# A change to a kernel

A Trainium2 kernel in raw Bass. Each change is traced through the code before it is run; then its result is given, and at the end why.

## The inputs

From the reference program:

~~~python
kernel_name = 'mk_flamingo_gated_d1_seqx_r8_a8e2fe'
~~~

The reference program's inputs, by name, type and shape:

~~~text
x: float32 [4, 256, 256]
ctx_2048: float32 [4, 256, 256]
g_xattn: float32 [1]
g_ffn: float32 [1]
L0_xattn_ln_w: float32 [256]
L0_xattn_ln_b: float32 [256]
L0_xattn_wq: float32 [2048, 256]
L0_xattn_wq_scale: float32 []
L0_xattn_q_in_scale: float32 [256]
L0_xattn_wqx: float32 [2048, 256]
L0_xattn_wqx_scale: float32 []
L0_xattn_qx_in_scale: float32 [256]
L0_xattn_wk: float32 [1024, 256]
L0_xattn_wk_scale: float32 []
L0_xattn_k_in_scale: float32 [256]
L0_xattn_wv: float32 [1024, 256]
L0_xattn_wv_scale: float32 []
L0_xattn_v_in_scale: float32 [256]
L0_xattn_w_kv_x: float32 [2048, 256]
L0_xattn_qln_w: float32 [128]
L0_xattn_qln_b: float32 [128]
L0_xattn_kln_w: float32 [128]
L0_xattn_kln_b: float32 [128]
L0_xattn_qxln_w: float32 [128]
L0_xattn_qxln_b: float32 [128]
L0_xattn_kxln_w: float32 [128]
L0_xattn_kxln_b: float32 [128]
L0_xattn_wproj: float32 [256, 4096]
L0_xattn_proj_w_scale: float32 []
L0_xattn_proj_in_scale: float32 []
L0_xattn_proj_smooth: float32 [4096]
L0_ffn_gate_w: float32 [64, 256]
L0_ffn_gate_up_proj: float32 [64, 256, 192]
L0_ffn_down_proj: float32 [64, 96, 256]
L0_ffn_shared_gate_w: float32 [192, 256]
L0_ffn_shared_up_w: float32 [192, 256]
L0_ffn_shared_down_w: float32 [256, 192]
~~~

## The kernel

This version passes the check below. Parts that the changes do not touch are left out, as marked.

~~~python
import concourse.bass as bass
from concourse import mybir
from contextlib import ExitStack
def flamingo_kernel(nc: bass.Bass, t: dict, out: bass.AP):
    F32 = mybir.dt.float32
    F32R = mybir.dt.float32r
    BF16 = mybir.dt.bfloat16
    U16 = mybir.dt.uint16
    ALU = mybir.AluOpType
    ACT = mybir.ActivationFunctionType
    AX = mybir.AxisListType
    P = 128
    NB, SEQ, H = t["x"].shape
# ... lines 14 to 16 left out
    T = NB * SEQ
    NT = T // P
# ... lines 19 to 23 left out
    I = I2 // 2
    SI = t["L0_ffn_shared_gate_w"].shape[0]
    K = 6
    CAP = 64
    NPAIR = E // 2
    RING = 4
    VRING = 5
    XW = H + E + 2
# ... lines 32 to 38 left out
    with ctx:
        def sb(name, shape, dt=F32, of=attn_mem):
            return of.enter_context(nc.sbuf_tensor(name, shape, dt))
        def sem(name):
            return ctx.enter_context(nc.semaphore(name))
# ... lines 44 to 50 left out
        gate = sb("gate", [P, 4], of=ctx)
        x_sb = sb("x_sb", [P, NT, H], of=ctx)
# ... lines 53 to 94 left out
        stat = q_tok[:, 0, 0:6 * NT].rearrange("p (n k) -> p n k", k=6)
        mv = q_tok[:, 0, 6 * NT:8 * NT].rearrange("p (n k) -> p n k", k=2)
        rs8 = q_tok[:, 0, 8 * NT:9 * NT]
# ... lines 98 to 107 left out
        def sm(name, shape, dt=F32):
            return sb(name, shape, dt, of=ctx)
        xs = sm("xs", [P, NT, XW])
        gateT = sm("gateT", [P, HC, E])
        nlmax = sm("nlmax", [P, NT])
        lsum = sm("lsum", [P, NT])
        lrec = sm("lrec", [P, NT])
        hxT = sm("hxT", [P, HC, T])
        w_up_b = sm("w_up_b", [P, 2, 2, HC, I2])
        w_down_b = sm("w_down_b", [I, 2, 2, H])
        w_up = [w_up_a[:, 0], w_up_a[:, 1], w_up_b[:, 0], w_up_b[:, 1]]
        w_down = [w_down_a[:, 0], w_down_a[:, 1], w_down_b[:, 0], w_down_b[:, 1]]
        sguT = sm("sguT", [P, HC, 2 * SI])
        sdT = sm("sdT", [SI // 2, 2, H])
        sg_act = sm("sg_act", [P, 2, SI])
        s_up = sm("s_up", [P, 2, SI])
        s_act = sm("s_act", [P, 2, SI])
        s_actT = sm("s_actT", [SI // 2, 2, 2, P])
        lsh = sm("lsh", [P, NT, E])
        lexp = sm("lexp", [P, NT, E])
        top8 = sm("top8", [P, NT, 8])
        marked = sm("marked", [P, NT, E + 2])
        mask = sm("mask", [P, NT // 2, 2, E])
        iota_t = sm("iota_t", [P, T])
        from_end = sm("from_end", [P, T // 2])
        rank = sm("rank", [P, T // 2])
        cand = sm("cand", [P, 2 * CAP])
        firsts = sm("firsts", [E, CAP])
        tok = sm("tok", [E, CAP])
        pick = sm("pick", [E, 2, NPAIR])
        tok_slot = sm("tok_slot", [P, NPAIR])
        idx_all = sm("idx_all", [P, NPAIR], mybir.dt.uint32)
        idx_cur = sm("idx_cur", [P, RING], mybir.dt.uint32)
        zero_row = sm("zero_row", [1, XW])
        gx = sm("gx", [P, RING, XW])
        gxT = sm("gxT", [P, 2, HC, P])
        w_slot = sm("w_slot", [P, RING])
        silu_g = sm("silu_g", [P, I])
        hid = sm("hid", [P, I])
# ... lines 147 to 152 stand in the diff
        vec_loaded = sem("vec_loaded")
        scal_loaded = sem("scal_loaded")
        x_loaded = [sem(f"x_loaded{b}") for b in range(NB)]
        ctx_loaded = sem("ctx_loaded")
        w_loaded = [sem("w_loaded0"), sem("w_loaded1")]
        wq0_loaded = sem("wq0_loaded")
# ... lines 159 to 166 left out
        pool_turn = sem("pool_turn")
# ... lines 168 to 201 left out
        gate_ready = sem("gate_ready")
# ... lines 203 to 205 left out
        wx_loaded = [sem(f"wx_loaded{i}") for i in range(RING)]
# ... lines 207 to 225 left out
        slots_done = sem("slots_done")
        idx_ready = sem("idx_ready")
# ... lines 228 to 233 left out
        idx_copied = sem("idx_copied")
        gx_loaded = [sem(f"gx_loaded{i}") for i in range(RING)]
        gxT_filled = sem("gxT_filled")
        gxT_ready = sem("gxT_ready")
        w_slot_ready = sem("w_slot_ready")
        up_done = sem("up_done")
        silu_ready = sem("silu_ready")
        hid_ready = sem("hid_ready")
        hidT_filled = sem("hidT_filled")
        hidT_ready = sem("hidT_ready")
# ... lines 244 to 249 stand in the diff
        NSUB = G * NB
        NU = NSUB // 2
        MAXLAG = 2
        KV_ORDER = [(0, 0), (1, 0), (0, 1), (1, 1)]
        class Sub:
# ... lines 255 to 293 left out
            return names
        FILL_AT = {name: i for i, name in enumerate(all_fills())}
        class Fill:
            def __init__(self, *name):
                i = FILL_AT[name]
                self.bank, self.filled, self.free, self.drained = i % 2, i + 1, i // 2, i // 2 + 1
# ... lines 300 to 306 stand in the diff
            before = it * (RING - len(SCATTERED))
            return before + (u if kind == "last" or u < 0 else sum(v not in SCATTERED for v in range(u)))
        NIT = NPAIR // RING
        F_BANK = [0, 1, 0, 0, 0]
        block = ctx.enter_context(nc.Block())
        def qk_parts(x):
# ... lines 313 to 325 left out
        def _(sp):
            def load_x(b):
                sp.dma_start(x_sb[:, TPB * b:TPB * (b + 1), :], t["x"][b, :, :].rearrange("(n p) h -> p n h", p=P)
# ... lines 329 to 331 left out
            sp.wait_ge(rows_clear, 1)
            load_vectors(sp, VECTORS[:7])
            load_x(2)
            load_x(3)
            def load_rows(dst, name, row, n, done):
                sp.dma_start(dst, t[name][row:row + n * D, :].rearrange("(r p) h -> p r h", p=P)).then_inc(done, 16)
# ... lines 338 to 344 left out
            def load_wp(g):
                for ty in range(NTYPE):
                    sp.dma_start(wp_raw[:, :, ty, :],
                                 t["L0_xattn_wproj"][:, bass.ds(g * (HPG * D) + ty * G * HPG * D, HPG * D)]
                                 .rearrange("(o p) d -> p o d", p=P)).then_inc(wp_loaded, 16)
            def load_pair(i, u):
                sp.dma_start(w_up[u].rearrange("p e c j -> p (e c) j"),
                             t["L0_ffn_gate_up_proj"][bass.ds(i * 2, 2), :, :].rearrange("e (c p) j -> p (e c) j", p=P)
                             ).then_inc(wx_loaded[u], 16)
                sp.dma_start(w_down[u],
                             t["L0_ffn_down_proj"][bass.ds(i * 2, 2), :, :].rearrange("e i h -> i e h")
                             ).then_inc(wx_loaded[u], 16)
            load_kv(0, 0)
            sp.dma_start(ctx_raw, t["ctx_2048"].rearrange("b (n p) h -> p (b n) h", p=P)).then_inc(ctx_loaded, 16)
            load_kv(0, 1)
            load_wq(0, wq0_raw, wq0_loaded)
            sp.wait_ge(aux_filled, Fill("KV", 1, 1, 0).filled)
            load_wq(1, w_raw[:, 4:8, :], w_loaded[1])
            load_kv(1, 0)
            sp.wait_ge(aux_filled, Fill("WQ", 1, 0).filled)
            for u in range(2):
                load_pair(u, u)
            sp.wait_ge(xq_ready, NB - 1)
            load_wp(0)
            for j in range(G // 2):
                if j > 0:
                    sp.wait_ge(aux_filled, Fill("KV", 1, 0, j).filled)
                    load_wq(2 * j, w_raw[:, 0:4, :], w_loaded[0])
                    sp.wait_ge(aux_filled, Fill("KV", 1, 1, j).filled)
                    load_wq(2 * j + 1, w_raw[:, 4:8, :], w_loaded[1])
                    if j + 1 < G // 2:
                        sp.wait_ge(aux_filled, Fill("WQ", 1, 2 * j).filled)
                        load_kv(j + 1, 0)
                sp.wait_ge(aux_filled, Fill("WQ", 1, 2 * j + 1).filled)
                if j + 1 < G // 2:
                    load_kv(j + 1, 1)
                else:
                    sp.dma_start(gate_raw, t["L0_ffn_gate_w"]).then_inc(raw_loaded, 16)
                    for i, name in enumerate(("L0_ffn_shared_gate_w", "L0_ffn_shared_up_w")):
                        sp.dma_start(shared_raw[:, 2 * i:2 * i + 2, :], t[name].rearrange("(a p) h -> p a h", a=2)
                                     ).then_inc(raw_loaded, 16)
                    sp.dma_start(sdown_raw, t["L0_ffn_shared_down_w"].rearrange("(o p) i -> p o i", p=P)
                                 ).then_inc(raw_loaded, 16)
                sp.wait_ge(aux_filled, Fill("WP", 1, 2 * j).filled)
                load_wp(2 * j + 1)
                sp.wait_ge(aux_filled, Fill("WP", 1, 2 * j + 1).filled)
                if j + 1 < G // 2:
                    load_wp(2 * j + 2)
            sp.wait_ge(qk_normed, 2 * NSUB)
            for u in range(2, RING):
# ... lines 395 to 400 stand in the diff
            with sp.Fori(1, NIT) as it:
# ... lines 402 to 407 stand in the diff
                sp.dma_start(out_v[:, n:n + 2, :], x_sb[:, n:n + 2, :]).then_inc(out_stored, 16)
            sp.wait_ge(out_stored, 16 * (NT // 2))
        @block.gpsimd
        def _(pool):
            nc.gpsimd.memset(vec_rows[:, :], 0.0).then_inc(rows_clear, 1)
            nc.gpsimd.memset(ident[:, :], 0.0).then_inc(memset_done, 1)
# ... lines 414 to 416 left out
            for m, fill in ((ident, 1.0), (center, 1.0 - 1.0 / D)):
                nc.gpsimd.affine_select(out=m[:, :], in_=m[:, :], compare_op=ALU.not_equal, fill=fill,
                                        base=0, pattern=[[-1, P]], channel_multiplier=1).then_inc(const_ready, 1)
            def ln_rstd(b):
                pool.wait_ge(var8_ready, b + 1)
                nt = slice(TPB * b, TPB * (b + 1))
# ... lines 423 to 431 left out
            def rstd_of(seq, last, w):
                at = slice(0, 4) if w == 4 else slice(4, 12)
                pool.wait_ge(ss_ready, seq + 1)
                pool.sem_inc(pool_turn, 1)
                nc.gpsimd.tensor_scalar(var8[:, at], ss[:, at], 1.0 / D, EPS, ALU.mult, ALU.add
                                        ).then_inc(pool_chain, 1)
                pool.wait_ge(pool_chain, seq + 1)
                wait(pool, qk_normed, last + 1)
# ... lines 440 to 445 left out
            def p_norm(s, r):
                pool.wait_ge(rsum_ready, s.m + (r + 1))
                pool.sem_inc(pool_turn, 1)
                for st in range(TPB):
                    ins = nc.gpsimd.tensor_scalar(p_sb[:, r, st, :], p_sb[:, r, st, :], rsum[:, r, st:st + 1], 1.0,
                                                  ALU.mult, ALU.mult)
                ins.then_inc(p_ready, 1)
            def round_cat(s, ty):
                pool.wait_ge(magic_ready, s.a * 2 + (ty + 1))
                nc.gpsimd.tensor_tensor(yc_bf[:, ty, :], yc_bf[:, ty, :], mg_bf[:, ty, :], ALU.add
# ... lines 456 to 459 left out
            def f_pow(b):
                pool.wait_ge(f_var_ready, b + 1)
                nt = slice(TPB * b, TPB * (b + 1))
# ... lines 463 to 466 left out
            for i in range(NSUB + MAXLAG):
# ... lines 468 to 485 left out
                    f_pow(0)
                if i == NSUB - 1:
                    f_pow(1)
                if i == NSUB:
                    pool.wait_ge(qk_normed, 2 * NSUB)
                    nc.gpsimd.memset(xs[:, :, H + E:], -1.0).then_inc(fillers_ready, 1)
# ... lines 492 to 497 stand in the diff
            pool.wait_ge(f_const_clear, 1)
            nc.gpsimd.affine_select(out=pick[:, :, :], in_=pick[:, :, :], compare_op=ALU.not_equal, fill=1.0,
                                    base=0, pattern=[[-1, 2], [-2, NPAIR]], channel_multiplier=1
                                    ).then_inc(f_const_ready, 1)
            nc.gpsimd.iota(iota_t[:, :], pattern=[[1, T]], base=0, channel_multiplier=0,
                           allow_small_or_imprecise_dtypes=True).then_inc(f_const_ready, 1)
            def shared_mult(n):
                pool.wait_ge(shared_silu_ready, n + 1)
                wait(pool, shared_T_filled, n - 1)
                nc.gpsimd.tensor_tensor(s_act[:, n % 2, :], s_up[:, n % 2, :], sg_act[:, n % 2, :],
                                        ALU.mult).then_inc(shared_act_ready, 1)
            for n in range(NT):
# ... lines 510 to 536 stand in the diff
                act.wait_ge(ctxT_filled, i + 1)
                nc.scalar.activation(ctxT[:, 0, i // 2, (i % 2) * 512:(i % 2 + 1) * 512],
                                     pT_ps[:, i % 2, :, :].rearrange("p a b -> p (a b)"), ACT.Copy
                                     ).then_inc(ctxhi_ready, 1)
            def ln_out(b):
                act.wait_ge(vec_ready, 1)
# ... lines 543 to 547 left out
            def quant_y(b):
                act.wait_ge(yT_ready, b + 1)
                wait(act, xq_ready, b - 1)
# ... lines 551 to 583 left out
            nc.scalar.activation(gate[:, 3:4], minus_half[:, 0:1], ACT.Identity)
# ... lines 585 to 605 left out
            def squares_kv(n, t):
                seq = kv_seq(n, t)
                act.wait_ge(proj_done, seq + 1)
                wait(act, ss_ready, seq)
                nc.scalar.activation(sq[:, 0:4 * D].rearrange("p (a b) -> p a b", a=2), proj_ps[:, :, 0:2 * D],
                                     ACT.Square).then_inc(sq_ready, 1)
            def squares_q(s):
                seq = q_seq(s.a)
                act.wait_ge(proj_done, seq + 1)
                wait(act, ss_ready, seq)
# ... lines 616 to 625 left out
            def evac_Tq(s, ty):
# ... lines 627 to 630 left out
                wait(act, qk_lo_ready["TX" if ty == 0 else "TQ"], s.a + ty)
# ... lines 632 to 635 left out
            def evac_Tk(n, ty):
# ... lines 637 to 640 left out
                wait(act, qk_lo_ready["TKx" if ty == 0 else "TKs"], n + ty)
# ... lines 642 to 645 left out
            def q_hi(s, ty):
# ... lines 647 to 649 left out
                wait(act, s_ready, s.m - (0 if ty else 2))
                full, (hi, lo) = qk_parts(x)
                nc.scalar.activation(hi, full, ACT.Copy).then_inc(qk_hi_ready[x], 1)
            def k_hi(n, ty):
# ... lines 654 to 656 left out
                wait(act, s_ready, 8 * n - (0 if ty else 2))
                full, (hi, lo) = qk_parts(x)
                nc.scalar.activation(hi, full, ACT.Copy).then_inc(qk_hi_ready[x], 1)
            def exps(s, r):
                act.wait_ge(max_ready, s.m + (r + 1))
                wait(act, pT_filled, s.m + (r - 3))
# ... lines 663 to 667 left out
            def y_of(s, ty):
# ... lines 669 to 672 left out
                wait(act, magic_ready, s.a * 2 + (ty - 1))
# ... lines 674 to 679 left out
            def shared_T(n):
                act.wait_ge(shared_T_filled, n + 1)
                nc.scalar.activation(s_actT[:, n % 2, :, :].rearrange("p a s -> p (a s)"),
                                     work_ps[0:SI // 2, 3, 0:2 * P], ACT.Copy).then_inc(shared_T_ready, 1)
# ... lines 684 to 697 left out
            for i in range(NSUB + MAXLAG):
# ... lines 699 to 711 left out
                if i == 2:
                    act.wait_ge(scal_loaded, 16 * len(SCALARS))
                    nc.scalar.activation(gate[:, 0:1], scal[:, 6:7], ACT.Tanh).then_inc(gate_ready, 1)
                    nc.scalar.activation(gate[:, 2:3], scal[:, 7:8], ACT.Tanh).then_inc(gate_ready, 1)
# ... lines 716 to 741 left out
            nc.scalar.activation(lexp[:, 0:NT // 2, :], lsh[:, 0:NT // 2, :], ACT.Exp).then_inc(lexp_ready, 1)
            evac_fT(3)
            act.wait_ge(x1_ready, NT)
            for i, (dst, src) in enumerate((
                    (sguT[:, 0, :], work_ps[:, 1, 0:2 * SI]), (sguT[:, 1, :], work_ps[:, 2, 0:2 * SI]),
                    (sdT[:, :, :].rearrange("p a h -> p (a h)"), work_ps[0:SI // 2, 3, :]))):
# ... lines 748 to 751 left out
            nc.scalar.activation(lexp[:, NT // 2:, :], lsh[:, NT // 2:, :], ACT.Exp).then_inc(lexp_ready, 1)
            for n in range(NT):
                act.wait_ge(shared_up_done, n + 1)
                wait(act, shared_act_ready, n - 1)
                nc.scalar.activation(s_up[:, n % 2, :], work_ps[:, 1 + n % 2, SI:2 * SI], ACT.Copy)
                nc.scalar.activation(sg_act[:, n % 2, :], work_ps[:, 1 + n % 2, 0:SI], ACT.Silu
# ... lines 758 to 760 left out
            shared_T(NT - 1)
            def eo_hi(it, u, kind):
                i = it * RING + u
                act.wait_ge(down_done, i + 1)
                wait(act, combined, kept(it, u, kind))
                nc.scalar.activation(eo[:, 0, :], work_ps[:, 3, 0:H], ACT.Copy, scale=w_slot[:, u:u + 1]
                                     ).then_inc(eo_hi_ready, 1)
            def evac_gxT(i, u):
                act.wait_ge(gxT_filled, i + 1)
                wait(act, up_done, i - 1)
                nc.scalar.activation(gxT[:, u % 2, :, :].rearrange("p c s -> p (c s)"), work_ps[:, 0, 0:HC * P],
                                     ACT.Copy).then_inc(gxT_ready, 1)
            def silus(i):
                act.wait_ge(up_done, i + 1)
                wait(act, hid_ready, i)
                nc.scalar.activation(silu_g[:, :], work_ps[:, 1, 0:I], ACT.Silu).then_inc(silu_ready, 1)
            def pairs(it, kind):
                for u in range(RING):
                    i = it * RING + u
                    if not (kind == "last" and u == RING - 1):
# ... lines 781 to 787 stand in the diff
            pairs(0, "first")
            with act.Fori(1, NIT - 1) as it:
                pairs(it, "mid")
            pairs(NIT - 1, "last")
        @block.vector
        def _(dve):
            chain = [0]
            def link(ins):
                chain[0] += 1
                ins.then_inc(dve_chain, 1)
                dve.wait_ge(dve_chain, chain[0])
            def ln_stats(b):
                tiles = range(TPB * b, TPB * (b + 1))
                dve.wait_ge(x_loaded[b], 16)
                for n in tiles:
                    ins = nc.vector.bn_stats(stat[:, n, :], x_sb[:, n, :])
                link(ins)
                for n in tiles:
                    ins = nc.vector.bn_aggr(mv[:, n, :], stat[:, n, :])
                link(ins)
                nt = slice(TPB * b, TPB * (b + 1))
                nc.vector.tensor_scalar(mv[:, nt, 1], mv[:, nt, 1], 1.0 + EPS, EPS * EPS, ALU.mult, ALU.add
                                        ).then_inc(var8_ready, 1)
            def ln_norm(b):
                dve.wait_ge(rstd8_ready, b + 1)
                for n in range(TPB * b, TPB * (b + 1)):
                    ins = nc.vector.tensor_scalar(h_sb[:, n, :], x_sb[:, n, :], mv[:, n, 0:1], rs8[:, n:n + 1],
                                                  ALU.subtract, ALU.mult)
                ins.then_inc(h_ready, 1)
            def vectors():
                dve.wait_ge(vec_filled, 1)
                link(nc.vector.tensor_copy(vec[:, :], proj_ps[:, 0, 0:52]))
                link(nc.vector.tensor_scalar(vec[:, QW:QW + 4], vec[:, QW:QW + 4], SM_SCALE, None, ALU.mult))
                nc.vector.reciprocal(rvec[:, INS:INS + 8], vec[:, INS:INS + 8])
                nc.vector.reciprocal(rvec[:, SMO:SMO + 32], vec[:, SMO:SMO + 32]).then_inc(vec_ready, 1)
            def weight_scales():
                dve.wait_ge(scal_loaded, 16 * len(SCALARS))
                for i in range(4):
                    ins = nc.vector.tensor_scalar(wscale[:, i, :], vec[:, INS + 2 * i:INS + 2 * i + 2],
                                                  scal[:, i:i + 1], None, ALU.mult)
                ins.then_inc(wscale_ready, 1)
            def quant_exponents(b):
                y, mg = q_y[b % 2], q_mg[b % 2]
                dve.wait_ge(y_ready, b + 1)
                wait(dve, xq_ready, b - 1)
                link(nc.vector.tensor_scalar(y, y, FP8_MAX, -FP8_MAX, ALU.min, ALU.max))
                link(nc.vector.tensor_scalar(mg.bitcast(U16), y.bitcast(U16), 0x7F80, None, ALU.bitwise_and))
            def quant_round(b):
                y, mg = q_y[b % 2], q_mg[b % 2]
                link(nc.vector.tensor_scalar(mg, mg, 2.0 ** -6, 24.0, ALU.max, ALU.mult))
                nc.vector.tensor_tensor(y, y, mg, ALU.add).then_inc(z_ready, 1)
# ... lines 839 to 903 left out
            def sums(seq, w):
                dve.wait_ge(sq_ready, seq + 1)
                nc.vector.tensor_reduce(ss[:, w - 4:2 * w - 4], sq[:, 0:w * D].rearrange("p (a d) -> p a d", d=D), AX.X,
                                        ALU.add).then_inc(ss_ready, 1)
            def scaled_kv(n, t):
# ... lines 909 to 912 left out
                nc.vector.tensor_tensor(
# ... lines 914 to 916 left out
                    ALU.mult).then_inc(qk_normed, 1)
            def scaled_q(s):
# ... lines 919 to 921 left out
                nc.vector.tensor_tensor(
# ... lines 923 to 925 left out
                    ALU.mult).then_inc(qk_normed, 1)
# ... lines 927 to 942 left out
            def magic(s, ty):
                f = Fill("Vx" if ty else "Vs", s.a)
                dve.wait_ge(aux_free[f.bank], f.drained)
                wait(dve, catq_ready, s.a * 4 + 2 * (ty - 1))
# ... lines 947 to 966 left out
            def x1_stats(b):
                tiles = range(TPB * b, TPB * (b + 1))
                for n in tiles:
                    nc.vector.scalar_tensor_tensor(x_sb[:, n, :], acc[:, n, :], gate[:, 1:2], x_sb[:, n, :],
                                                   ALU.mult, ALU.add).then_inc(x1_ready, 1)
# ... lines 972 to 1021 left out
            for i in range(NSUB + MAXLAG):
# ... lines 1023 to 1077 left out
                if i == NSUB - 4:
                    dve.wait_ge(gate_ready, 1)
                    link(nc.vector.tensor_scalar(gate[:, 1:2], gate[:, 0:1], scal[:, 4:5], scal[:, 5:6],
                                                 ALU.mult, ALU.mult))
# ... lines 1082 to 1096 left out
            link(nc.vector.tensor_tensor(rank[:, :], work_ps[:, 0, :], from_end[:, :], ALU.mult))
            def first_ones(dst, src):
                for r in range(CAP // 8):
                    ins = nc.vector.max(dst[:, 8 * r:8 * r + 8], src)
                    link(ins)
                    if r < CAP // 8 - 1:
                        link(nc.vector.match_replace(src, dst[:, 8 * r:8 * r + 8], src, 0.0))
            first_ones(cand[:, 0:CAP], rank[:, :])
            dve.sem_inc(halves_ready, 1)
            dve.wait_ge(upper_moved, 1)
            link(nc.vector.tensor_scalar(cand[0:E, CAP:2 * CAP], work_ps[0:E, 0, 0:CAP], float(T // 2), 0.0,
                                         ALU.subtract, ALU.max))
            first_ones(firsts, cand[0:E, :])
            nc.vector.tensor_scalar(tok[:, :], firsts[:, :], -1.0, float(T), ALU.mult, ALU.add).then_inc(tok_ready, 1)
# ... lines 1111 to 1117 stand in the diff
                for e in range(2):
                    half = slice(e * CAP, (e + 1) * CAP)
                    ins = nc.vector.tensor_scalar(w_slot[half, u:u + 1],
                                                  gx[half, u, :][:, bass.ds(i * 2 + (H + e), 1)],
                                                  1.0, None, ALU.mult)
                ins.then_inc(w_slot_ready, 1)
            def eo_lo(it, u, kind):
# ... lines 1125 to 1130 stand in the diff
                nc.vector.tensor_scalar(onehot[:, u % 2, :], iota_t[:, :], tok_slot[:, bass.ds(i, 1)], None,
                                        ALU.is_equal).then_inc(onehot_ready, 1)
            def gated(i):
                dve.wait_ge(silu_ready, i + 1)
                wait(dve, hidT_filled, i)
                nc.vector.tensor_tensor(hid[:, :], work_ps[:, 1, I:2 * I], silu_g[:, :], ALU.mult
                                        ).then_inc(hid_ready, 1)
            def evac_hidT(i):
                dve.wait_ge(hidT_filled, i + 1)
                wait(dve, down_done, i)
                nc.vector.tensor_copy(hidT[:, :], work_ps[0:I, 2, 0:P]).then_inc(hidT_ready, 1)
            def pairs(it, kind):
                for u in range(RING):
                    i = it * RING + u
                    if not (kind == "last" and u >= RING - 2):
                        take_scores(it + (u + 2) // RING, i + 2, (u + 2) % RING)
# ... lines 1147 to 1154 stand in the diff
            pairs(0, "first")
# ... lines 1156 to 1163 stand in the diff
        @block.tensor
        def _(pe):
            pe.wait_ge(const_ready, 2)
            def transpose_h(b):
                pe.wait_ge(h_ready, b + 1)
                wait(pe, yT_ready, b - 1)
# ... lines 1170 to 1174 left out
            def transpose_ctx(i):
                pe.wait_ge(ctx_loaded, 16)
                wait(pe, ctx_ready, i - 1)
# ... lines 1178 to 1189 left out
            def fill_kv(c, x, j):
                f = Fill("KV", c, x, j)
                pe.wait_ge(w_loaded[x], 64 * j + 32 if x == 1 or j == 0 else 64 * j)
                wait(pe, aux_free[f.bank], f.free)
                center_or_turn(aux_ps[:, f.bank, :], w_raw[:, 4 * x:4 * x + 4, :], c, 2)
            def fill_wq(c, g):
# ... lines 1196 to 1200 left out
                wait(pe, aux_free[f.bank], f.free)
# ... lines 1202 to 1215 left out
            def wait_drained(*names):
                for bank in range(2):
                    last = max((Fill(*n).drained for n in names if Fill(*n).bank == bank), default=0)
                    wait(pe, aux_free[bank], last)
            def project_kv(n, t):
# ... lines 1221 to 1226 left out
                wait(pe, qk_normed, seq)
                wait(pe, v_ready, 2 * n + t)
# ... lines 1229 to 1237 left out
                tok = slice(b * SEQ + t * P, b * SEQ + (t + 1) * P)
# ... lines 1239 to 1243 left out
            def project_q(s):
# ... lines 1245 to 1247 left out
                wait(pe, qk_normed, seq)
                wait(pe, v_ready, min(s.a + 2, 2 * NU))
# ... lines 1250 to 1278 left out
            def pe_free(f):
                wait(pe, aux_free[f.bank], f.free)
            def scores(s, k):
# ... lines 1282 to 1286 left out
                wait(pe, exp_done, s.m + (k - 1))
# ... lines 1288 to 1292 left out
            def fill_pT(s, r):
                pe.wait_ge(p_ready, s.m + (r + 1))
                wait(pe, pT_ready, s.m + (r - 1))
# ... lines 1296 to 1415 left out
            pe.wait_ge(x1_ready, NT)
            for c in range(HC):
                for a in range(4):
                    ins = nc.tensor.transpose(work_ps[:, 1 + c, a * (SI // 2):(a + 1) * (SI // 2)],
                                              shared_raw[:, a, c * P:(c + 1) * P], ident[0:SI // 2, 0:SI // 2])
                ins.then_inc(prep_filled, 1)
            for a in range(2):
                for o in range(HC):
                    ins = nc.tensor.transpose(work_ps[0:SI // 2, 3, a * H + o * P:a * H + (o + 1) * P],
# ... lines 1425 to 1430 left out
            def shared_up(n):
                pe.wait_ge(prep_ready, 2 + n % 2)
                wait(pe, shared_silu_ready, n - 1)
                for c in range(HC):
                    ins = nc.tensor.matmul(work_ps[:, 1 + n % 2, 0:2 * SI], hxT[:, c, n * P:(n + 1) * P],
                                           sguT[:, c, :], start=(c == 0), stop=(c == HC - 1))
                ins.then_inc(shared_up_done, 1)
            def shared_transpose(n):
                pe.wait_ge(shared_act_ready, n + 1)
                wait(pe, shared_T_ready, n)
                for a in range(2):
                    ins = nc.tensor.transpose(work_ps[0:SI // 2, 3, a * P:(a + 1) * P],
# ... lines 1443 to 1452 left out
            for j in range(NT // 2):
                ins = nc.tensor.transpose(work_ps[:, 0, j * P:(j + 1) * P],
                                          mask[:, j, :, :].rearrange("p a e -> p (a e)"), ident[:, :])
            ins.then_inc(maskT_filled, 1)
            for n in range(NT):
                if n == 5:
                    pe.wait_ge(halves_ready, 1)
                    nc.tensor.matmul(work_ps[0:E, 0, 0:CAP], ident[:, E:2 * E], cand[:, 0:CAP], start=True, stop=True
                                     ).then_inc(upper_moved, 1)
                shared_transpose(n)
                if n + 2 < NT:
                    shared_up(n + 2)
                shared_down(n)
            pe.wait_ge(tok_ready, 1)
            pe.wait_ge(f_const_ready, 3)
# ... lines 1468 to 1474 stand in the diff
                pe.wait_ge(gx_loaded[u], it * 16 + 16)
                wait(pe, gxT_ready, i)
                for c in range(HC):
                    ins = nc.tensor.transpose(work_ps[:, 0, c * P:(c + 1) * P], gx[:, u, c * P:(c + 1) * P],
                                              ident[:, :])
                ins.then_inc(gxT_filled, 1)
            def up(it, i, u):
                pe.wait_ge(gxT_ready, i + 1)
                pe.wait_ge(wx_loaded[u], it * 32 + 32)
                wait(pe, hid_ready, i)
                for e in range(2):
                    for c in range(HC):
                        ins = nc.tensor.matmul(work_ps[e * CAP:(e + 1) * CAP, 1, 0:I2],
                                               gxT[:, u % 2, c, e * CAP:(e + 1) * CAP], w_up[u][:, e, c, :],
                                               start=(c == 0), stop=(c == HC - 1))
                ins.then_inc(up_done, 1)
            def combine(u, part):
                for n in range(NT):
                    ins = nc.tensor.matmul(out_ps[:, n, :], onehot[:, u % 2, n * P:(n + 1) * P], eo[:, part, :],
                                           start=False, stop=False, skip_group_check=True)
                if part == 1:
                    ins.then_inc(combined, 1)
            def transpose_hid(i):
                pe.wait_ge(hid_ready, i + 1)
                wait(pe, hidT_ready, i)
                nc.tensor.transpose(work_ps[0:I, 2, 0:P], hid[:, :], ident[:, :]).then_inc(hidT_filled, 1)
            def down(i, u):
                pe.wait_ge(hidT_ready, i + 1)
                wait(pe, eo_ready, i)
                for e in range(2):
                    ins = nc.tensor.matmul(work_ps[e * CAP:(e + 1) * CAP, 3, 0:H], hidT[:, e * CAP:(e + 1) * CAP],
                                           w_down[u][:, e, :], start=True, stop=True)
                ins.then_inc(down_done, 1)
            def combine_pair(it, u, kind):
                pe.wait_ge(eo_hi_ready, kept(it, u, kind) + 1)
                pe.wait_ge(onehot_ready, kept(it, u, kind) + 1)
                combine(u, 0)
                pe.wait_ge(eo_ready, it * RING + (u + 1))
                combine(u, 1)
            def pairs(it, kind):
                for u in range(RING):
                    i = it * RING + u
                    transpose_hid(i)
                    if not (kind == "last" and u == RING - 1):
                        up(it + (u + 1) // RING, i + 1, (u + 1) % RING)
                    if not (kind == "last" and u >= RING - 2):
                        transpose_gx(it + (u + 2) // RING, i + 2, (u + 2) % RING)
                    if u == 0 and kind != "first":
                        combine_pair(it - 1, RING - 1, "mid")
                    elif u > 0 and not scattered(u - 1, kind):
                        combine_pair(it, u - 1, kind)
                    down(i, u)
            pe.wait_ge(idx_ready, 2)
            transpose_gx(0, 0, 0)
            transpose_gx(0, 1, 1)
            up(0, 0, 0)
            for k in range(8):
                nc.tensor.transpose(work_ps[:, 3, (k % 4) * P:(k % 4 + 1) * P], ident[:, :], ident[:, :])
            pairs(0, "first")
            with pe.Fori(1, NIT - 1) as it:
                pairs(it, "mid")
            pairs(NIT - 1, "last")
            combine_pair(NIT - 1, RING - 1, "last")
_OUT = (4, 256, 256)
def kernel(**inputs):
# ... lines 1540 to 1545 left out
    for name in sorted(inputs):
# ... lines 1547 to 1550 left out
        args[name] = nc.dram_tensor(f"in_{name}", a.shape, _mybir.dt.from_np(a.dtype), kind="ExternalInput").ap()
    out = nc.dram_tensor("out_0", _OUT, _mybir.dt.float32, kind="ExternalOutput").ap()
# ... lines 1553 to 1555 left out
~~~

## The check

Each version is built for the chip and then run in the instruction-level simulator with its race detector on. The run must end, and the outputs must be finite and agree with the reference within bounds. A version can fail by a data race, a semaphore race, a deadlock, NaN or inf, wrong values, a read of memory that it has not written, or a refusal by the build. The simulator fills memory that was never written with NaN and refuses most reads of bytes that still belong to an earlier tile.

## Change 1, to the kernel above

~~~diff
--- before.py
+++ after.py
@@ -147,6 +147,11 @@
         hidT = sm("hidT", [I, P])
         eo = sm("eo", [P, 2, H], F32R)
         onehot = sm("onehot", [P, 2, T], F32R)
+        eo_whole = sm("eo_whole", [P, 2, H])
+        idx_both = sm("idx_both", [CAP, 2, NPAIR], mybir.dt.uint32)
+        idx_sums = sm("idx_sums", [CAP, 2, RING], mybir.dt.uint32)
+        sums_sb = sm("sums_sb", [P, NT, H])
+        sums_dram = nc.dram_tensor("sums_dram", [T + 1, H], F32, kind="Internal").ap()
         rows_dram = nc.dram_tensor("rows_dram", [T + 1, XW], F32, kind="Internal").ap()
         out_ps = ctx.enter_context(nc.psum_tensor("out_ps", [P, NT, H], F32))
         work_ps = ctx.enter_context(nc.psum_tensor("work_ps", [P, 4, 512], F32))
@@ -244,6 +249,12 @@
         down_done = sem("down_done")
         eo_hi_ready = sem("eo_hi_ready")
         eo_ready = sem("eo_ready")
+        eo_clear = sem("eo_clear")
+        sums_cleared = sem("sums_cleared")
+        sums_added = [sem(f"sums_added{k}") for k in range(2)]
+        sums_idx = sem("sums_idx")
+        sums_loaded = sem("sums_loaded")
+        scattered_in = sem("scattered_in")
         onehot_ready = sem("onehot_ready")
         combined = sem("combined")
         x2_ready = sem("x2_ready")
@@ -300,7 +311,7 @@
         def wait(eng, s, value):
             if not (isinstance(value, int) and value <= 0):
                 eng.wait_ge(s, value)
-        SCATTERED = ()
+        SCATTERED = (0, 2)
         def scattered(u, kind):
             return u in SCATTERED and kind != "last"
         def kept(it, u, kind):
@@ -395,6 +406,10 @@
                 load_pair(u, u)
             sp.wait_ge(f_const_ready, 1)
             sp.dma_start(rows_dram[T:T + 1, :], zero_row[:, :]).then_inc(rows_stored, 16)
+            sp.wait_ge(eo_clear, 1)
+            sp.dma_start(sums_dram[0:T, :].rearrange("(n p) h -> p n h", p=P),
+                         eo_whole[:, 0:1, :].to_broadcast([P, NT, H])).then_inc(sums_cleared, 16)
+            sp.dma_start(sums_dram[T:T + 1, :], eo_whole[0:1, 0, :]).then_inc(sums_cleared, 16)
             sp.wait_ge(fillers_ready, 1)
             sp.wait_ge(scores_ready, 2)
             sp.dma_start(rows_dram[0:T, :].rearrange("(n p) w -> p n w", p=P), xs[:, :, :]).then_inc(rows_stored, 16)
@@ -402,6 +417,9 @@
                 for u in range(RING):
                     sp.wait_ge(down_done, it * RING + (u - RING + 1))
                     load_pair(it * RING + u, u)
+            for k in range(2):
+                sp.wait_ge(sums_added[k], 32 * (NIT - 1))
+            sp.dma_start(sums_sb[:, :, :], sums_dram[0:T, :].rearrange("(n p) h -> p n h", p=P)).then_inc(sums_loaded, 16)
             out_v = out.rearrange("b (n p) h -> p (b n) h", p=P)
             for n in range(0, NT, 2):
                 sp.wait_ge(x2_ready, n + 2)
@@ -492,6 +510,7 @@
             f_pow(NB - 1)
             pool.wait_ge(x1_ready, NT)
             nc.gpsimd.memset(zero_row[:, :], 0.0).then_inc(f_const_ready, 1)
+            nc.gpsimd.memset(eo_whole[:, :, :], 0.0).then_inc(eo_clear, 1)
             nc.gpsimd.iota(from_end[:, :], pattern=[[-1, T // 2]], base=T, channel_multiplier=0,
                            allow_small_or_imprecise_dtypes=True).then_inc(f_const_ready, 1)
             nc.gpsimd.memset(pick[:, :, :], 0.0).then_inc(f_const_clear, 1)
@@ -510,27 +529,63 @@
                 shared_mult(n)
             pool.wait_ge(idx_ready, 1)
             pool.wait_ge(rows_stored, 32)
-            def gathers(it, first):
-                if not first:
-                    for u in range(RING):
-                        pool.wait_ge(gx_loaded[u], it * 16)
-                        pool.sem_inc(pool_turn, 1)
-                    nc.gpsimd.tensor_copy(idx_cur[:, :], idx_all[:, bass.ds(it * RING, RING)]).then_inc(idx_copied, 1)
-                    pool.wait_ge(idx_copied, it)
+            def gather(it, u):
+                pool.wait_ge(gxT_filled, it * RING + (u - RING + 1))
+                pool.sem_inc(pool_turn, 1)
+                pool.wait_ge(w_slot_ready, it * RING + (u - RING + 1))
+                pool.sem_inc(pool_turn, 1)
+                nc.gpsimd.indirect_dma_start(gx[:, u, :], None, rows_dram[:, :],
+                                             bass.IndirectOffsetOnAxis(idx_cur[:, u:u + 1], 0)
+                                             ).then_inc(gx_loaded[u], 16)
+            def add_sums(it, k, e):
+                half = slice(e * CAP, (e + 1) * CAP)
+                nc.gpsimd.indirect_dma_start(sums_dram[:, :],
+                                             bass.IndirectOffsetOnAxis(idx_sums[:, e, SCATTERED[k]:SCATTERED[k] + 1], 0),
+                                             eo_whole[half, k, :], None, compute_op=ALU.add
+                                             ).then_inc(sums_added[k], 16)
+            def gathers_and_sums(it, first):
+                for u in range(RING):
+                    pool.wait_ge(gx_loaded[u], it * 16)
                     pool.sem_inc(pool_turn, 1)
-                idx = idx_all if first else idx_cur
-                for u in range(RING):
-                    if not first:
-                        pool.wait_ge(gxT_filled, it * RING + (u - RING + 1))
-                        pool.sem_inc(pool_turn, 1)
-                        pool.wait_ge(w_slot_ready, it * RING + (u - RING + 1))
-                        pool.sem_inc(pool_turn, 1)
-                    nc.gpsimd.indirect_dma_start(gx[:, u, :], None, rows_dram[:, :],
-                                                 bass.IndirectOffsetOnAxis(idx[:, u:u + 1], 0)
-                                                 ).then_inc(gx_loaded[u], 16)
-            gathers(0, True)
-            with pool.Fori(1, NIT) as it:
-                gathers(it, False)
+                nc.gpsimd.tensor_copy(idx_cur[:, :], idx_all[:, bass.ds(it * RING, RING)]).then_inc(idx_copied, 1)
+                pool.wait_ge(idx_copied, it)
+                pool.sem_inc(pool_turn, 1)
+                gather(it, 0)
+                gather(it, 1)
+                if first:
+                    pool.wait_ge(idx_ready, 3)
+                    pool.sem_inc(pool_turn, 1)
+                    pool.wait_ge(sums_cleared, 32)
+                else:
+                    pool.wait_ge(sums_added[1], it * 32 - 32)
+                pool.sem_inc(pool_turn, 1)
+                nc.gpsimd.tensor_copy(idx_sums[:, :, :], idx_both[:, :, bass.ds(it * RING - RING, RING)]
+                                      ).then_inc(sums_idx, 1)
+                pool.wait_ge(sums_idx, it)
+                pool.sem_inc(pool_turn, 1)
+                pool.wait_ge(eo_ready, it * RING + (SCATTERED[0] - RING + 1))
+                pool.sem_inc(pool_turn, 1)
+                add_sums(it, 0, 0)
+                gather(it, 2)
+                pool.wait_ge(sums_added[0], it * 32 - 16)
+                pool.sem_inc(pool_turn, 1)
+                add_sums(it, 0, 1)
+                gather(it, 3)
+                pool.wait_ge(sums_added[0], it * 32)
+                pool.sem_inc(pool_turn, 1)
+                pool.wait_ge(eo_ready, it * RING + (SCATTERED[1] - RING + 1))
+                pool.sem_inc(pool_turn, 1)
+                add_sums(it, 1, 0)
+                pool.wait_ge(sums_added[1], it * 32 - 16)
+                pool.sem_inc(pool_turn, 1)
+                add_sums(it, 1, 1)
+            for u in range(RING):
+                nc.gpsimd.indirect_dma_start(gx[:, u, :], None, rows_dram[:, :],
+                                             bass.IndirectOffsetOnAxis(idx_all[:, u:u + 1], 0)
+                                             ).then_inc(gx_loaded[u], 16)
+            gathers_and_sums(1, True)
+            with pool.Fori(2, NIT) as it:
+                gathers_and_sums(it, False)
         @block.scalar
         def _(act):
             def ctx_hi(i):
@@ -781,7 +836,8 @@
                         silus(i + 1)
                     if not (kind == "last" and u >= RING - 2):
                         evac_gxT(i + 2, u + 2)
-                    eo_hi(it, u, kind)
+                    if not scattered(u, kind):
+                        eo_hi(it, u, kind)
             evac_gxT(0, 0)
             evac_gxT(1, 1)
             silus(0)
@@ -1111,7 +1167,9 @@
             dve.wait_ge(slots_done, 1)
             nc.vector.tensor_copy(idx_all[:, :], work_ps[:, 0, 0:NPAIR]).then_inc(idx_ready, 1)
             nc.vector.tensor_copy(tok_slot[:, :], work_ps[:, 0, 0:NPAIR]).then_inc(idx_ready, 1)
-            dve.wait_ge(idx_ready, 2)
+            nc.vector.tensor_copy(idx_both[:, :, :], work_ps[0:CAP, 0, 0:2 * NPAIR].rearrange("p (e n) -> p e n", e=2)
+                                  ).then_inc(idx_ready, 1)
+            dve.wait_ge(idx_ready, 3)
             dve.wait_ge(f_const_ready, 4)
             def take_scores(it, i, u):
                 dve.wait_ge(gx_loaded[u], it * 16 + 16)
@@ -1125,6 +1183,16 @@
                 dve.wait_ge(eo_hi_ready, kept(it, u, kind) + 1)
                 nc.vector.scalar_tensor_tensor(eo[:, 1, :], work_ps[:, 3, 0:H], w_slot[:, u:u + 1],
                                                eo[:, 0, :].bitcast(F32), ALU.mult, ALU.subtract).then_inc(eo_ready, 1)
+            def eo_all(it, u):
+                k = SCATTERED.index(u)
+                dve.wait_ge(down_done, it * RING + (u + 1))
+                wait(dve, sums_added[k], it * 32)
+                dve.wait_ge(sums_cleared, 32)
+                nc.vector.tensor_scalar(eo_whole[:, k, :], work_ps[:, 3, 0:H], w_slot[:, u:u + 1], 1.0,
+                                        ALU.mult, ALU.mult).then_inc(eo_ready, 1)
+            def add_scattered(n):
+                nc.vector.scalar_tensor_tensor(x_sb[:, n, :], sums_sb[:, n, :], gate[:, 2:3], x_sb[:, n, :],
+                                               ALU.mult, ALU.add).then_inc(scattered_in, 1)
             def build_onehot(it, u, kind):
                 wait(dve, combined, kept(it, u - 1, kind))
                 i = it * RING + u
@@ -1147,8 +1215,16 @@
                     evac_hidT(i)
                     if not (kind == "last" and u == RING - 1):
                         gated(i + 1)
-                    build_onehot(it, u, kind)
-                    eo_lo(it, u, kind)
+                    if scattered(u, kind):
+                        eo_all(it, u)
+                    else:
+                        build_onehot(it, u, kind)
+                        if kind == "last" and u == RING - 1:
+                            dve.wait_ge(gate_ready, 2)
+                            dve.wait_ge(sums_loaded, 16)
+                            for n in range(NT):
+                                add_scattered(n)
+                        eo_lo(it, u, kind)
             take_scores(0, 0, 0)
             take_scores(0, 1, 1)
             gated(0)
@@ -1156,8 +1232,8 @@
             with dve.Fori(1, NIT - 1) as it:
                 pairs(it, "mid")
             pairs(NIT - 1, "last")
-            dve.wait_ge(gate_ready, 2)
-            dve.wait_ge(combined, NPAIR)
+            dve.wait_ge(scattered_in, NT)
+            dve.wait_ge(combined, kept(NIT - 1, RING, "last"))
             for n in range(NT):
                 nc.vector.scalar_tensor_tensor(x_sb[:, n, :], out_ps[:, n, :], gate[:, 2:3], x_sb[:, n, :],
                                                ALU.mult, ALU.add).then_inc(x2_ready, 1)
@@ -1468,7 +1544,8 @@
             for e in range(2):
                 ins = nc.tensor.matmul(work_ps[e * CAP:(e + 1) * CAP, 0, 0:NPAIR], tok[:, :], pick[:, e, :],
                                        start=True, stop=True)
-            ins.then_inc(slots_done, 1)
+            nc.tensor.matmul(work_ps[0:CAP, 0, NPAIR:2 * NPAIR], tok[:, :], pick[:, 1, :], start=True, stop=True
+                             ).then_inc(slots_done, 1)
             for i in range(30):
                 nc.tensor.transpose(work_ps[:, 3, (i % 4) * P:(i % 4 + 1) * P], ident[:, :], ident[:, :])
             def transpose_gx(it, i, u):
~~~

### Trace

1. The diff, hunk by hunk.
   - Buffers: `eo_whole`, `idx_both`, `idx_sums`, `sums_sb` in SBUF, and `sums_dram` in DRAM.
   - Semaphores: `eo_clear`, `sums_cleared`, `sums_added[0..1]`, `sums_idx`, `sums_loaded`, `scattered_in`.
   - `SCATTERED = (0, 2)`, which changes `kept`.
   - SP: clears `sums_dram`, and at the end loads `sums_sb`.
   - Pool: memset of `eo_whole`; gathers interleaved with accumulating scatters.
   - ACT: `eo_hi` skipped for scattered slots.
   - DVE: a third copy, `idx_both`, out of `work_ps` bank 0; `idx_ready` wait raised to 3; `eo_all`, `add_scattered`; the final waits.
   - PE: a third slots matmul into bank 0, with `slots_done` moved to it.

2. Sizes. `mask` is viewed as `p (a e)` and transposed into `work_ps[:, 0, j * P:(j + 1) * P]`, all 128 partitions, so 2E = 128. That gives E = 64, NPAIR = 32, NIT = 8, T = 1024, NT = 8, H = 256. SBUF growth per partition is 2048 + 256 + 32 + 8192 = 10528 bytes. The total cannot be formed, as many allocations are left out.

3. `kept`. For first and mid kinds, `before = 2*it` and the kept slots are u = 1 and 3.
   - Trip 0: slot 1 has index 0, slot 3 has index 1.
   - Trip 3: indices 6 and 7.
   - Last trip 7: indices 14 to 17.
   - `kept(7, 4, "last")` = 18, which is the number of `combined` increments (7*2 + 4). The final wait is reachable and complete.
   - PE's `combine_pair(it - 1, 3, "mid")` at the start of trip 7 waits for 14 on `eo_hi_ready`: index 13 plus 1. This agrees.

4. Does `onehot` with `u % 2` lose its double buffer when both kept slots are odd? `build_onehot(it, 3)` waits for `combined >= kept(it, 2) = 2*it + 1`, so index 2*it, the slot at u = 1, is finished. `build_onehot(it, 1)` waits for 2*it, so the previous trip's u = 3 is finished. On the last trip u = 0 waits for only 13, but it writes buffer 0, which no kept slot used before; u = 1 waits for 14. The reuse is ordered by these waits.

5. Can DVE, PE and Pool block each other? Pool in trip 1 waits for `eo_ready >= 1` after gathers 0 and 1 of that trip. Slot 0 of trip 0 supplies it, needing only the first gathers. `gather(1, 2)` waits for `gxT_filled` 3 and `w_slot_ready` 3, both reached in trip 0 from those first gathers. `eo_all(1, 0)` waits for `sums_added[0] >= 32`, reached by two scatters that need no trip-1 result. In trip 4 the scatter needs `eo_ready >= 13`, slot 0 of trip 3. The last Pool trip 7 brings both counters to 224 = `32 * (NIT - 1)`, as SP expects. No cycle appears.

6. Are the accumulating DMAs ordered on `sums_dram`? The Trainium skill's DMA page says an accumulate reads its destination and writes it later, and that only the completion semaphore protects it. The code waits for `sums_added[0] >= it * 32 - 16` before the second half, `it * 32` before k = 1, then the same pattern on `sums_added[1]`, with `it * 32 - 32` at the next trip. The clear is covered by `pool.wait_ge(sums_cleared, 32)`. Each counter has one DMA in flight at a time. Repeated index T for unused places lands on spare row T, which the final load does not read.

7. `eo_whole` reuse. The Pool memset precedes SP's reads through `eo_clear`; DVE overwrites only after `sums_cleared >= 32`, and later after `sums_added[k] >= it * 32`. `w_slot` is written by `take_scores` on DVE before `evac_hidT(i)`, whose increment leads through PE to `down_done`, which `eo_all` waits for. The bank 3 read is protected, since `down` waits for `eo_ready >= i`.

8. Index layout. The old pair of matmuls puts expert 2n on partitions 0-63 and 2n+1 on 64-127, columns 0-31. The third puts `tok` of expert 2n+1 on partitions 0-63, columns 32-63. Its `start=True` clears bits and no data, as the PSUM page states, so columns 0-31 survive. The view `p (e n)` then reads e = 0 and e = 1 correctly. `slots_done` sits on the last matmul, and matmuls complete in program order.

9. Who may overwrite bank 0 before all three copies have read it? DVE runs, with one increment each:
   `idx_all <- work_ps[:, 0, 0:NPAIR]` (idx_ready 1), `tok_slot <- ...` (2), `idx_both <- work_ps[0:CAP, 0, 0:2 * NPAIR]` (3).
   The next PE writer of bank 0 is `transpose_gx(0, 0, 0)`, which writes `work_ps[:, 0, 0:128]`, then 128:256. Before it stands `pe.wait_ge(idx_ready, 2)`, unchanged by the diff. At value 2 only the first two copies are known to be finished; the third may still be reading columns 0-63 of partitions 0-63.

10. Does another wait close it? Inside `transpose_gx`, `pe.wait_ge(gx_loaded[0], 16)` depends on the first gather. Pool issues that after `pool.wait_ge(idx_ready, 1)` and `rows_stored >= 32`; neither follows the third copy. `wait(pe, gxT_ready, 0)` emits nothing. Pool's `idx_ready >= 3` comes in `gathers_and_sums(1, True)`, after the first gathers and after the wait for `gx_loaded`, so it does not order `gx_loaded[0]` at 16. The 30 warm-up transposes write bank 3 and wait for nothing from DVE. DVE's own wait for 3 holds DVE alone. So no chain leads from the end of the third copy to the first transpose. The second, `transpose_gx(0, 1, 1)`, waits for `gx_loaded[1]` and `gxT_ready` 1, also from parties that do not wait for the third copy.

11. Consequence. The gather will usually take longer than a small copy, so the values may well be right, but the order is by timing only. The same bytes and the same bank are read by DVE and written by PE. The PSUM page requires such accesses to be guarded by semaphore per bank and quadrant.

12. The tail. `add_scattered` waits for `sums_loaded` and `gate_ready`; the final DVE loop waits for `scattered_in >= 8` before updating `x_sb` again. These close.

13. Weighing. The scatter arithmetic and counters hold. The unordered pair is the `idx_both` copy out of `work_ps` bank 0 against the first `transpose_gx`, with the PE threshold still 2 where three readers now exist. It lies on every run's dependency graph, so the race detector is expected to report it as a data race.

Verdict before the run: it fails with a data race (chance of passing: 9 in 100).

### Result

The version failed with a data race.

~~~text
PsumBankConflict: PSUM bank conflict (core 0): PE WRITE(work_ps) and the earlier DVE READ(work_ps) both use PSUM bank 4, partitions 0-31, and nothing orders them: the earlier instruction is DVE instruction #1065 and engine PE is only synchronized with DVE instructions through #1064.
Prior Instruction I-5992 : DVE TensorCopy out=[dt.uint32@idx_both_set:[[64, 64], [1, 64]]] in=[dt.float32@work_ps_set:[[2048, 64], [1, 64]]]  update:S[idx_ready]++1
Current Instruction I-11260 :  PE Matmult wait:S[gx_loaded0]>=16 out=[dt.float32@work_ps_set:[[2048, 128], [1, 128]]] in=[dt.float32@ident_set:[[128, 128], [1, 128]], dt.float32@gx_set:[[1288, 128], [1, 128]]] start_tensor_calc=True stop_tensor_calc=True is_transpose=True tile_size=(128, 128) tile_position=(0, 0) 
~~~

## Trying a fix

Steps 9 and 10 found this. DVE #1065, the TensorCopy with a 64-column uint32 output, is the `idx_both` copy; the Matmult waiting for `gx_loaded0` is the first `transpose_gx`. Synchronization through #1064 matches PE's threshold 2. It must count all three copies.

~~~diff
--- before.py
+++ after.py
@@ -1602,5 +1602,5 @@
                         combine_pair(it, u - 1, kind)
                     down(i, u)
-            pe.wait_ge(idx_ready, 2)
+            pe.wait_ge(idx_ready, 3)
             transpose_gx(0, 0, 0)
             transpose_gx(0, 1, 1)
~~~

The third `idx_ready` increment sits on the `idx_both` copy, so PE cannot write bank 0 until that read is complete. All three increments come from DVE and wait for nothing PE does after this point, so no deadlock is added. Pool's wait for 1 needs only `idx_all`. The remaining risk is a fault this one hid, most likely in the accumulating scatters, whose unused places repeat row T; the printed counters otherwise close. Chance of passing: 85 in 100.

The patched version stopped with an error in the simulator.

~~~text
ValueError: indirect scatter repeats destination indices within one instruction (index: positions) {1024: [42, 43, 44, 45, 46, 47, 48, 49, 50, 51, 52, 53, 54, 55, 56, 57, 58, 59, 60, 61, 62, 63]} with compute_op=add: trn2 combines the initial value with ONE of those positions' data, not all of them; destination indices must be unique within an indirect DMA
~~~

### A second try, on top of the first

The first fault is gone: the bank 0 conflict no longer appears, and another that it hid now shows. The message says that positions 42 to 63 of one accumulating scatter all name row 1024. That is T: `tok` is `firsts * -1 + T`, so each of the CAP places with no token becomes T. `idx_both` copies those values, and `add_sums` scatters a half with `compute_op=ALU.add`. Step 6 accepted the repeats because row T is never loaded, but the DMA page of the Trainium skill requires unique indices within one scatter. A repair can give each unused place its own cleared spare row. Place p takes T + p, in `idx_both` alone: the gathers may repeat their source row. All four `add_sums` calls take their indices from it.

~~~diff
--- before.py
+++ after.py
@@ -151,6 +151,8 @@
         idx_both = sm("idx_both", [CAP, 2, NPAIR], mybir.dt.uint32)
         idx_sums = sm("idx_sums", [CAP, 2, RING], mybir.dt.uint32)
+        spare_step = sm("spare_step", [CAP, 1])
+        tok_both = sm("tok_both", [CAP, 2 * NPAIR])
         sums_sb = sm("sums_sb", [P, NT, H])
-        sums_dram = nc.dram_tensor("sums_dram", [T + 1, H], F32, kind="Internal").ap()
+        sums_dram = nc.dram_tensor("sums_dram", [T + CAP, H], F32, kind="Internal").ap()
         rows_dram = nc.dram_tensor("rows_dram", [T + 1, XW], F32, kind="Internal").ap()
         out_ps = ctx.enter_context(nc.psum_tensor("out_ps", [P, NT, H], F32))
@@ -251,4 +253,5 @@
         eo_ready = sem("eo_ready")
         eo_clear = sem("eo_clear")
+        spare_ready = sem("spare_ready")
         sums_cleared = sem("sums_cleared")
         sums_added = [sem(f"sums_added{k}") for k in range(2)]
@@ -410,5 +413,5 @@
             sp.dma_start(sums_dram[0:T, :].rearrange("(n p) h -> p n h", p=P),
                          eo_whole[:, 0:1, :].to_broadcast([P, NT, H])).then_inc(sums_cleared, 16)
-            sp.dma_start(sums_dram[T:T + 1, :], eo_whole[0:1, 0, :]).then_inc(sums_cleared, 16)
+            sp.dma_start(sums_dram[T:T + CAP, :], eo_whole[0:CAP, 0, :]).then_inc(sums_cleared, 16)
             sp.wait_ge(fillers_ready, 1)
             sp.wait_ge(scores_ready, 2)
@@ -512,4 +515,6 @@
             nc.gpsimd.memset(zero_row[:, :], 0.0).then_inc(f_const_ready, 1)
             nc.gpsimd.memset(eo_whole[:, :, :], 0.0).then_inc(eo_clear, 1)
+            nc.gpsimd.iota(spare_step[:, :], pattern=[[1, 1]], base=0, channel_multiplier=1,
+                           allow_small_or_imprecise_dtypes=True).then_inc(spare_ready, 1)
             nc.gpsimd.iota(from_end[:, :], pattern=[[-1, T // 2]], base=T, channel_multiplier=0,
                            allow_small_or_imprecise_dtypes=True).then_inc(f_const_ready, 1)
@@ -1168,5 +1173,9 @@
             nc.vector.tensor_copy(idx_all[:, :], work_ps[:, 0, 0:NPAIR]).then_inc(idx_ready, 1)
             nc.vector.tensor_copy(tok_slot[:, :], work_ps[:, 0, 0:NPAIR]).then_inc(idx_ready, 1)
-            nc.vector.tensor_copy(idx_both[:, :, :], work_ps[0:CAP, 0, 0:2 * NPAIR].rearrange("p (e n) -> p e n", e=2)
+            dve.wait_ge(spare_ready, 1)
+            link(nc.vector.tensor_scalar(tok_both[:, :], work_ps[0:CAP, 0, 0:2 * NPAIR], float(T), None, ALU.is_equal))
+            link(nc.vector.scalar_tensor_tensor(tok_both[:, :], tok_both[:, :], spare_step[:, 0:1],
+                                                work_ps[0:CAP, 0, 0:2 * NPAIR], ALU.mult, ALU.add))
+            nc.vector.tensor_copy(idx_both[:, :, :], tok_both[:, :].rearrange("p (e n) -> p e n", e=2)
                                   ).then_inc(idx_ready, 1)
             dve.wait_ge(idx_ready, 3)
~~~

Unused place p now names row T + p, below T + CAP, and real tokens keep their distinct rows, so no index repeats. The spare rows are cleared under the same `sums_cleared` count. Two `link` calls order the new DVE steps, and the third `idx_ready` increment still follows both bank 0 reads. New risks are 260 more bytes per partition, the one-column iota, and a fault in the scatters or the final sums that has not been reached yet. Chance of passing: 77 in 100.

The patched version passed the check.

The run confirms both repairs together; the patched version was not run on a chip. Threshold 3 orders the bank 0 writes after the last read of the slots, and T + p gives each unused place its own cleared row, so the patch cures both faults. PE's first transposes now also wait for DVE's two linked steps and for the third copy. The rule asks only for distinct destinations within one scatter; a spare row for each unused place is one way to get them, not the only one. The gathers may still repeat row T as a source.

## Why change 1 failed

The PSUM page of the Trainium skill has two engines on one bank and quadrant kept apart by semaphore. Before the change, two copies read `work_ps` bank 0 and PE's threshold of 2 covered both. The page says an overlap on a chip raises `PSUM_COLLISION` and corrupts reads. Here a gather stands between the first copy and the transpose, so an actual overlap looks unlikely, and the chip outcome is not run.

The second fault has its own rule, from the DMA page: destination indices must be unique within one indirect DMA, because of repeated ones only one write lands, with accumulate-add too. A completion semaphore orders separate DMAs and cannot order places inside one. Before the change no accumulating scatter used these indices; gathers repeated T only as a source. Row T is never loaded, so the lost additions there could not reach the output, but the rule was still broken.

The trace in hindsight. The verdict was right, and steps 9 and 10 decided it: the threshold against three readers, then every other route from the third copy to the first transpose ruled out. Step 6 missed the second fault. It saw the repeated T and excused it because row T is not loaded; that holds for the output values, but the check refuses repeated destinations in one scatter. Its waits between scatters hold.

Recounted and matching: 10528 bytes, 18 `combined` increments, `eo_ready` 13 in trip 4, and 224 on each `sums_added`. Step 2 inferred E = 64; the rows of 64 for `idx_both` in the first message support it.

To carry over. When a change adds one more reader of a PSUM bank, check that each later access of that bank and quadrant by another engine waits for that reader too, by a raised threshold or by another chain of waits. When it turns a gather's indices into scatter destinations, check that the indices within each DMA are unique, fillers included, even if the fillers' row is never read.
